# A change to a kernel

A Trainium2 kernel in raw Bass. Each change is traced through the code before it is run; then its result is given, and at the end why.

## The inputs

From the reference program:

~~~python
kernel_name = 'mk_cond_resid_d2_seqx_r8_08b205'
~~~

The reference program's inputs, by name, type and shape:

~~~text
x: float32 [128, 32, 256]
cond_2048: float32 [128, 256]
L0_cond_W_emb: float32 [256, 512]
L0_cond_b_emb: float32 [512]
L0_cond_g_norm: float32 [256]
L0_cond_W_qkv: float32 [256, 768]
L0_cond_g_q: float32 [16]
L0_cond_g_k: float32 [16]
L0_cond_W_out: float32 [256, 256]
L1_cond_W_ih: float32 [256, 768]
L1_cond_W_hh: float32 [256, 768]
L1_cond_b_ih: float32 [768]
L1_cond_b_hh: float32 [768]
~~~

## The kernel

This version passes the check below. Parts that the changes do not touch are left out, as marked.

~~~python
from contextlib import ExitStack
import concourse.bass as bass
from concourse import mybir
F32 = mybir.dt.float32
F32R = mybir.dt.float32r
ALU = mybir.AluOpType
ACT = mybir.ActivationFunctionType
AX_X = mybir.AxisListType.X
P = 128
B, T, D = 128, 32, 256
HEADS, DH = 16, 16
KC = D // P
GB = P // T
NG = B // GB
HC = HEADS // KC
PB = 32
# ... lines 17 to 19 left out
VW = DH + 1
# ... lines 21 to 24 left out
PE_X2T, PE_V, PE_S, PE_PV, PE_QKT, PE_OUT, PE_XT, PE_QK = 11, 4, 7, 8, 5, 10, 2, 3
ACT_LN, ACT_V, ACT_X2T, ACT_QKT, ACT_EXP, ACT_SQX, ACT_SQK, ACT_OT, ACT_XN, ACT_XHAT = 1, 4, 11, 5, 7, 0, 3, 9, 2, 1
DVE_QKN, DVE_SS, DVE_OT, DVE_MAX, DVE_RCP, DVE_XMOD, DVE_RES, DVE_O, DVE_PT = 4, 3, 8, 6, 7, 1, 9, 7, 6
POOL_XN, POOL_KEYS, POOL_OT, POOL_XLO, POOL_NEWTON = 3, 6, 10, 3, 1
# ... lines 29 to 33 left out
FIRST_LOOPED = 12
FIRST_SPREAD = 7
def adaptive_attention_gru(
    nc: bass.Bass, x, cond, w_emb, b_emb, g_norm, w_qkv, g_q, g_k, w_out, w_ih, w_hh, b_ih, b_hh, out,
):
    ctx = ExitStack()
    with ctx:
        def sb(name, shape, dt=F32):
            return ctx.enter_context(nc.sbuf_tensor(name, shape, dt))
        def bank(name):
            return ctx.enter_context(nc.psum_tensor(name, [P, BANK], F32))
        def sem(name):
            return ctx.enter_context(nc.semaphore(name))
        ident = sb("ident", [P, P])
        stage_w = sb("stage_w", [P, KC, 3 * D])
        stage_wo = sb("stage_wo", [P, KC, D])
        w_emb_sb = sb("w_emb_sb", [P, KC, 2 * D])
        w_hh_sb = sb("w_hh_sb", [P, KC, 3 * D])
        wqkv_hi = sb("wqkv_hi", [P, KC, 3 * D], F32R)
        wqkv_lo = sb("wqkv_lo", [P, KC, 3 * D], F32R)
        wo_parts = sb("wo_parts", [P, 2, KC, D], F32R)
        wo_hi, wo_lo = wo_parts[:, 0, :, :], wo_parts[:, 1, :, :]
        pair_hi = wo_parts
        wih_hi = sb("wih_hi", [P, KC, 3 * D], F32R)
        wih_lo = sb("wih_lo", [P, KC, 3 * D], F32R)
        vec_rows = sb("vec_rows", [8, P])
        vec_cols = sb("vec_cols", [P, 8])
# ... lines 61 to 68 stand in the diff
        parity = sb("parity", [P, 2])
        gqk_parity = sb("gqk_parity", [P, 2])
        mod_scale = sb("mod_scale", [P, KC, NG, GB])
        mod_shift = sb("mod_shift", [P, KC, NG, GB])
        condT = sb("condT", [P, KC, B])
        h = sb("h", [P, 4, D])
        hT_hi = sb("hT_hi", [P, KC, B], F32R)
        hT_lo = sb("hT_lo", [P, KC, B], F32R)
        x2_rows = w_emb_sb[:, :, :].rearrange("p c (s d) -> p (c s) d", s=2)
# ... lines 78 to 83 stand in the diff
        xn_hi = sb("xn_hi", [P, 2, D], F32R)
        xn_lo = sb("xn_lo", [P, 2, D], F32R)
        NS = 2 * HEADS + 1
# ... lines 87 to 91 left out
        newton_a = sb("newton_a", [P, 2, NS])
        newton_b = sb("newton_b", [P, 2, NS])
        rs = sb("rs", [P, 2, NS])
# ... lines 95 to 102 stand in the diff
        k_masked = operands[:, KD:KD + KM].rearrange("p (s r f) -> p s r f", s=2, r=2)
        v_rows = sb("v_rows", [P, 2, HEADS, VW])
        v_diag = sb("v_diag", [P, 4, GB, HEADS, VW])
        row_max = sb("row_max", [P, 2, HEADS])
        logits = sb("logits", [P, 2, HEADS * T])
        probsT = sb("probsT", [P, 2, HEADS, T])
# ... lines 109 to 111 left out
        oT_hi = sb("oT_hi", [P, 2, D], F32R)
        oT_lo = sb("oT_lo", [P, 2, D], F32R)
        x2 = sb("x2", [P, 4, D])
        x2T = sb("x2T", [P, KC * T * B])
        pair_lo = sb("pair_lo", [P, 2, KC, 2 * B], F32R)
        taken = [0]
        def gru_tile(*shape):
            n = 1
            for size in shape:
# ... lines 121 to 123 left out
            names = " ".join("abc"[:len(shape)])
            sizes = {k: v for k, v in zip("abc", shape)}
# ... lines 126 to 128 left out
        p_s = ctx.enter_context(nc.psum_tensor("bank3", [P, 2 * BANK], F32))
        p_o = bank("bank5")
        p_qk2 = ctx.enter_context(nc.psum_tensor("bank6", [P, 2 * BANK], F32))
# ... lines 132 to 144 left out
        ih_loaded = sem("ih_loaded")
        hh_loaded = sem("hh_loaded")
# ... lines 147 to 161 left out
        wqk_ready = sem("wqk_ready")
        wv_hi_ready = sem("wv_hi_ready")
        wv_ready = sem("wv_ready")
        wo_sum = sem("wo_sum")
        wo_hi_ready = sem("wo_hi_ready")
        wo_ready = sem("wo_ready")
        wih_hi_ready = sem("wih_hi_ready")
# ... lines 169 to 175 stand in the diff
        threes_ready = sem("threes_ready")
        first_ss = sem("first_ss")
        first_norm = sem("first_norm")
# ... lines 179 to 193 left out
        qkn_ready = sem("qkn_ready")
# ... lines 195 to 205 left out
        logits_ready = sem("logits_ready")
# ... lines 207 to 210 left out
        o_ready = sem("o_ready")
        oT_ready = sem("oT_ready")
        oT_hi_ready = sem("oT_hi_ready")
        oT_lo_ready = sem("oT_lo_ready")
        w_ps = sem("w_ps")
        x2_ready = sem("x2_ready")
# ... lines 217 to 227 left out
        h_ready = [sem(f"h_ready{c}") for c in range(KC)]
        hT_ps = [sem(f"hT_ps{c}") for c in range(KC)]
        hi_ready = [sem(f"hi_ready{c}") for c in range(KC)]
        lo_ready = [sem(f"lo_ready{c}") for c in range(KC)]
        pair_hi_ready = sem("pair_hi_ready")
        pair_lo_ready = sem("pair_lo_ready")
        y_ready = sem("y_ready")
# ... lines 235 to 237 left out
        x2_loaded = [sem(f"x2_loaded{i}") for i in range(4)]
        out_done = [sem(f"out_done{s}") for s in range(4)]
        def group(base, u, lag, count=NG):
            g = base + (u - lag)
            if isinstance(g, int) and not 0 <= g < count:
                return None
            return g
        def later(g, n):
            return not isinstance(g, int) or g >= n
        def spread(g, slot, parts):
            return (g - slot) * (8 * parts) + 16 * parts
        def pipeline(eng, body, last):
            for i in range(FIRST_LOOPED):
                body(i - i % UNROLL, i % UNROLL)
            with eng.Fori(FIRST_LOOPED // UNROLL, NG // UNROLL) as q:
                for u in range(UNROLL):
# ... lines 254 to 261 stand in the diff
            return min(g + n, NG) if isinstance(g, int) else g + n
        def norm_item(base, u, lag):
            n = group(base, u, lag, NG + LAG_QK)
            return None if isinstance(n, int) and n < LAG_QK else n
        def norm_columns(n):
            return 0, (NS - 1 if isinstance(n, int) and not FIRST_NORMED <= n < NG else NS)
        rz_banks = [p.rearrange("p (c f) -> p c f", c=KC)[:, :, 0:2 * P] for p in (p_qk2[:, :], p_s[:, :])]
        n_banks = [p_qkT, p_o]
        hT_banks = [p_xTw[:, 0:P], p_vx2[:, 0:P]]
        def pair_index(base, n):
            return (base // 4) * 2 + n if isinstance(base, int) else turn[0] * 2 + n
        def has_pair(base, n):
            return not isinstance(base, int) or base // 2 + n < T // 2
# ... lines 275 to 277 left out
        def gru_steps(eng, body):
            for s in range(4):
                body(0, s)
            with eng.Fori(1, T // 4 - 1) as q:
# ... lines 282 to 284 left out
            for s in range(4):
                body(T - 4, s)
        block = ctx.enter_context(nc.Block())
        @block.sync
        def _(sp):
            x_groups = x.rearrange("(g b) t d -> (b t) g d", b=GB)
            qkv_chunks = w_qkv.rearrange("(c p) n -> p c n", p=P)
            def load_x(lo, hi, loaded):
                sp.dma_start(x_in[:, lo:hi, 0:D], x_groups[:, lo:hi, :]).then_inc(loaded, 16)
            sp.dma_start(cond_sb[:, :], cond).then_inc(cond_loaded, 16)
            load_x(0, FIRST_PAIR, x_first_loaded)
            for row, vector in ((0, b_emb), (4, g_norm)):
                n = vector.shape[0] // P
                sp.dma_start(vec_rows[row:row + n, :], vector.rearrange("(n p) -> n p", p=P)).then_inc(vec_loaded, 16)
            sp.dma_start(stage_w[:, 1, 0:2 * D], qkv_chunks[:, 1, 0:2 * D]).then_inc(qk_loaded[1], 16)
            for row, gain in ((6, g_q), (7, g_k)):
                sp.dma_start(vec_rows[row:row + 1, :].rearrange("o (h d) -> o h d", d=DH),
                             gain.unsqueeze(0).unsqueeze(0).broadcast_to([1, HC, DH])).then_inc(vec_loaded, 16)
            load_x(FIRST_PAIR, 4, x_loaded[0])
            sp.wait_ge(qk_loaded[0], 16)
            sp.wait_ge(qk_loaded[1], 16)
            sp.dma_start(stage_w[:, :, 2 * D:3 * D], qkv_chunks[:, :, 2 * D:3 * D]).then_inc(wv_loaded, 16)
            load_x(4, 8, x_loaded[1])
# ... lines 308 to 317 stand in the diff
                sp.wait_ge(v_ready, v + 1)
                for b in range(GB):
                    rows = slice(T * b, T * b + T)
                    sp.dma_start(v_diag[rows, place, b, :, :].rearrange("p h f -> p (h f)"),
                                 v_rows[rows, slot, :, :].rearrange("p h f -> p (h f)"))\
                      .then_inc(v_diag_ready[slot], 16)
            def place_keys(g, slot):
                sp.wait_ge(k_masked_ready, g + 1)
                for i, (first, count) in enumerate(KEY_STRIPS):
                    rows = slice(PB * first, PB * (first + count))
                    sp.dma_start(k_diag[rows, slot, i % 2, :, :, :].rearrange("p r j k -> p (r j k)"),
                                 k_masked[rows, slot, :, :].rearrange("p r f -> p (r f)"))\
                      .then_inc(k_diag_ready[slot], 16)
            def body(base, u):
                g = group(base, u, SP_KEYS)
                if g is not None:
                    place_keys(g, (u - SP_KEYS) % 2)
                v = group(base, u, SP_V)
                if v is not None:
# ... lines 337 to 349 stand in the diff
            def load_rows(t, s):
                sp.dma_start(x2_rows[:, s, :], out[:, t, :]).then_inc(x2_loaded[s], 16)
            def store_rows(t, s):
                sp.wait_ge(y_ready, t + 1)
                sp.dma_start(out[:, t, :], x2_rows[:, s, :]).then_inc(out_done[s], 16)
            def rows(q, s):
                store_rows(q * 4 + s, s)
                if later(q, 1) or s >= 2:
                    sp.wait_ge(out_done[(s + 2) % 4], 16 * q + (16 if s >= 2 else 0))
# ... lines 359 to 361 left out
            for s in range(4):
                rows(0, s)
            with sp.Fori(1, T // 4 - 1) as q:
                for s in range(4):
                    rows(q, s)
            for s in range(2):
                rows(T // 4 - 1, s)
            store_rows(T - 2, 2)
            sp.wait_ge(last_y_ready[0], 1)
            sp.dma_start(out[:, T - 1, 0:P], x2_rows[:, 3, 0:P]).then_inc(out_done[3], 16)
            for s, done in enumerate(out_done):
                sp.wait_ge(done, 16 * (T // 4) + (16 if s == 3 else 0))
        @block.gpsimd
        def _(pool):
# ... lines 376 to 379 left out
            pool.memset(x_in[:, :, D:D + 1], (4.0 * RMS_EPS) ** 0.5 / SUM_SCALE_X).then_inc(eps_ready, 1)
# ... lines 381 to 390 left out
            def shift(g, slot):
# ... lines 392 to 396 left out
                pool.tensor_tensor(xn[:, slot, :].rearrange("p (c b t) -> p c b t", c=KC, b=GB),
                                   xmod[:, slot, :].rearrange("p (c b t) -> p c b t", c=KC, b=GB),
                                   mod_shift[:, :, g, :].unsqueeze(3).broadcast_to([P, KC, GB, T]),
                                   ALU.add).then_inc(xn_ready, 1)
# ... lines 401 to 425 left out
            def body(base, u):
# ... lines 427 to 432 left out
                o = group(base, u, POOL_OT)
                if o is not None:
                    attention_low_part(o, (u - POOL_OT) % 2)
                g = group(base, u, POOL_XLO)
                if g is not None:
                    input_low_part(g, (u - POOL_XLO) % 2)
                if turn_is(base, u, POOL_XLO):
                    second_norms()
# ... lines 441 to 460 stand in the diff
            pool.wait_ge(threes_ready, 1)
            pool.wait_ge(ones_ready, 2)
            def second_norms():
# ... lines 464 to 473 left out
            pipeline(pool, body, NG - 1 + POOL_OT)
            pool.wait_ge(x2T_ready, NG)
# ... lines 476 to 483 left out
            def step(base, s):
                t = base + s
                for c in range(KC):
# ... lines 487 to 504 stand in the diff
            act.dma_start(w_emb_sb[:, :, :], w_emb.rearrange("(c p) n -> p c n", p=P)).then_inc(emb_loaded, 16)
            act.dma_start(stage_w[:, 0, 0:2 * D], w_qkv.rearrange("(c p) n -> p c n", p=P)[:, 0, 0:2 * D])\
               .then_inc(qk_loaded[0], 16)
            act.preload_act_table_set("natural_log_exp_and_others")
            act.wait_ge(condT_ps, 1)
            act.copy(condT[:, :, :], p_w.rearrange("p (c b) -> p c b", c=KC)).then_inc(condT_ready, 1)
            def first_squares(lo, hi):
                for n in range(lo, hi):
                    if n >= 1:
                        act.wait_ge(ssx_ready, n)
                    act.activation(square_x[:, :], x_in[:, n, :], ACT.Square, scale=SUM_SCALE_X,
# ... lines 516 to 526 left out
            act.copy(vec_cols[:, :], p_o[:, 0:8]).then_inc(vec_cols_ready, 1)
            def projection_weights(c):
                act.wait_ge(qk_loaded[c], 16)
                act.copy(wqkv_hi[:, c, 0:2 * D], stage_w[:, c, 0:2 * D]).then_inc(wqk_hi_ready, 1)
# ... lines 531 to 536 left out
                act.activation(norm_first[:, 2, second], norm_first[:, 0, second], ACT.Ln).then_inc(ln_ready, LAG_QK)
                act.wait_ge(ln_ready, LAG_QK)
                act.activation(norm_first[:, 3, second], norm_first[:, 2, second], ACT.Exp, scale=-0.5)\
                   .then_inc(rs0_ready, LAG_QK)
# ... lines 541 to 560 stand in the diff
                if hi == NS:
                    act.wait_ge(ssx_ready, n + 1)
                act.activation(ln_ms[:, nslot, lo:hi], ss[:, nslot, lo:hi], ACT.Ln).then_inc(ln_ready, 1)
                act.wait_ge(ln_ready, n + 1)
                act.activation(rs0[:, nslot, lo:hi], ln_ms[:, nslot, lo:hi], ACT.Exp,
                               scale=-0.5).then_inc(rs0_ready, 1)
            def values(v, slot):
# ... lines 568 to 572 left out
                act.copy(v_rows[:, slot, :, 0:DH], p_v.rearrange("p (h d) -> p h d", h=HEADS)).then_inc(v_ready, 1)
            def result(d):
                act.wait_ge(x2T_ps, d + 1)
                act.copy(x2T[:, :].rearrange("p (c t g b) -> p c t g b", c=KC, t=T, b=GB)[:, :, :, d, :],
                         p_x2T.rearrange("p (c b t) -> p c t b", c=KC, b=GB)).then_inc(x2T_ready, 1)
            out_groups = out.rearrange("(g b) t d -> (b t) g d", b=GB)
            def store_results(o, slot):
                act.wait_ge(x2_ready, o + 1)
                groups = out_groups[:, bass.ds(o - 1, 2), :] if not isinstance(o, int) else out_groups[:, o - 1:o + 1, :]
                act.dma_start(groups, x2[:, slot - 1:slot + 1, :]).then_inc(x2_stored[slot // 2], 16)
            def queries_keys(g, slot):
# ... lines 584 to 587 left out
                act.copy(qkT[:, slot, :], p_qkT[:, :]).then_inc(qkT_ready, 1)
            def exponentials(g, slot):
                act.wait_ge(logits_ready, g + 1)
                act.activation(logits[:, slot, :], logits[:, slot, :], ACT.Exp).then_inc(probs_ready, 1)
            def input_squares(n, nslot):
                if isinstance(n, int):
                    if n % 4 == 0:
                        act.wait_ge(x_loaded[n // 4], 16)
                    if n == FIRST_LOOPED - 1:
                        for loaded in x_loaded[FIRST_LOOPED // 4:]:
                            act.wait_ge(loaded, 16)
# ... lines 599 to 615 left out
            def input_high_part(m, slot):
# ... lines 617 to 619 left out
                act.copy(xn_hi[:, slot, :], xn[:, slot, :]).then_inc(xn_hi_ready, 1)
# ... lines 621 to 632 left out
            def body(base, u):
# ... lines 634 to 644 left out
                if turn_is(base, u, NG + ACT_QKT):
# ... lines 646 to 649 left out
                g = group(base, u, ACT_EXP)
                if g is not None:
                    exponentials(g, (u - ACT_EXP) % 2)
# ... lines 653 to 658 left out
                g = group(base, u, ACT_OT)
                if g is not None:
                    attention_high_part(g, (u - ACT_OT) % 2)
# ... lines 662 to 665 left out
                if n is not None and not turn_is(base, u, ACT_XHAT + 1):
                    scaled_input(n, (u - ACT_XHAT) % 2)
                if turn_is(base, u, ACT_XHAT):
# ... lines 669 to 687 stand in the diff
                e = s % 2
                if later(t, 1):
                    for c in range(KC):
# ... lines 691 to 697 stand in the diff
                def update_gate(c):
                    act.activation(z_g[:, c, :], rz_banks[e][:, c, P:2 * P], ACT.Sigmoid).then_inc(z_ready[c], 1)
                def new_gate(c):
# ... lines 701 to 710 left out
            act.dma_start(out[:, T - 1, P:D], x2_rows[:, 3, P:D]).then_inc(out_done[3], 16)
        @block.vector
        def _(dve):
            dve.memset(operands[:, 0:KD], 0.0).then_inc(k_diag_clear, 1)
            dve.wait_ge(ident_ready, 1)
            dve.tensor_reduce(head_rows[:, :], ident[:, :].rearrange("p (h d) -> p h d", d=DH),
                              AX_X, ALU.add).then_inc(parity_step, 1)
            dve.wait_ge(parity_step, 1)
            dve.tensor_reduce(parity[:, :], head_rows[:, :].rearrange("p (n r) -> p r n", r=2),
                              AX_X, ALU.add).then_inc(parity_step, 1)
            dve.wait_ge(threes_ready, 1)
# ... lines 722 to 730 left out
            def modulation():
                dve.wait_ge(vec_cols_ready, 1)
                dve.tensor_scalar(bemb1[:, :], bemb[:, 0:KC], 1.0, None, ALU.add).then_inc(vec_ready, 1)
                dve.wait_ge(emb_ps, 1)
                dve.wait_ge(vec_ready, 1)
                for c in range(KC):
                    last = dve.tensor_scalar(mod_scale[:, c, :, :].rearrange("p g b -> p (g b)"),
                                             p_s[:, c * B:c * B + B], bemb1[:, c:c + 1], gnorm[:, c:c + 1],
                                             ALU.add, ALU.mult)
                last.then_inc(scale_ready, 1)
            def shifts_and_gains():
                for c in range(KC):
                    last = dve.tensor_scalar(mod_shift[:, c, :, :].rearrange("p g b -> p (g b)"),
                                             p_s[:, (KC + c) * B:(KC + c) * B + B], bemb[:, KC + c:KC + c + 1], None,
                                             ALU.add)
                last.then_inc(mod_ready, 1)
# ... lines 747 to 753 left out
            def projection_weights(c):
                dve.wait_ge(wqk_hi_ready, c + 1)
                dve.tensor_tensor(wqkv_lo[:, c, 0:2 * D], stage_w[:, c, 0:2 * D], wqkv_hi[:, c, 0:2 * D].bitcast(F32),
                                  ALU.subtract).then_inc(wqk_ready, 1)
            def value_weights():
                dve.wait_ge(wv_hi_ready, 1)
                dve.tensor_tensor(wqkv_lo[:, :, 2 * D:3 * D], stage_w[:, :, 2 * D:3 * D],
                                  wqkv_hi[:, :, 2 * D:3 * D].bitcast(F32), ALU.subtract).then_inc(wv_ready, 1)
            def output_weights():
                dve.wait_ge(wo_loaded, 16)
                dve.wait_ge(ident_ready, 1)
                for c in range(KC):
                    last = dve.tensor_tensor(stage_wo[:, c, c * P:c * P + P], stage_wo[:, c, c * P:c * P + P],
                                             ident[:, :], ALU.add)
                last.then_inc(wo_sum, 1)
                dve.wait_ge(wo_sum, 1)
                dve.tensor_copy(wo_hi[:, :, :], stage_wo[:, :, :]).then_inc(wo_hi_ready, 1)
# ... lines 771 to 783 stand in the diff
                                  ALU.subtract).then_inc(wih_ready, 1)
            def normalized(g, slot, nslot):
                dve.wait_ge(rs_ready, g + LAG_QK + 1)
                if later(g, 2):
                    dve.wait_ge(qkT_ps, g - 1)
                dve.tensor_tensor(qkn[:, slot, :].rearrange("p (h d) -> p h d", d=DH),
                                  p_qk[slot][:, :].rearrange("p (h d) -> p h d", d=DH),
                                  rs[:, nslot, 0:2 * HEADS].unsqueeze(2).broadcast_to([P, 2 * HEADS, DH]),
                                  ALU.mult).then_inc(qkn_ready, 1)
            def sums_of_squares(g, nslot):
                dve.wait_ge(sq_ready, g + 1)
                dve.tensor_reduce(ss[:, nslot, 0:2 * HEADS], square_qk[:, :, :],
                                  AX_X, ALU.add).then_inc(ssqk_ready, 1)
            def attention_transposed(o, slot):
                dve.wait_ge(o_ready, o + 1)
# ... lines 799 to 805 left out
            def shifted_scores(g, slot):
# ... lines 807 to 809 left out
                dve.tensor_tensor(logits[:, slot, :].rearrange("p (i h k) -> p i h k", i=2, k=T), s_heads,
                                  row_max[:, slot, :].rearrange("p (i h) -> p i h", i=2).unsqueeze(3)
                                  .broadcast_to([P, 2, HEADS // 2, T]),
                                  ALU.subtract).then_inc(logits_ready, 1)
# ... lines 814 to 817 left out
            def attention_output(o, slot):
                dve.wait_ge(inv_ready, o + 1)
                dve.tensor_tensor(o_sb[:, slot, :].rearrange("p (n d) -> p n d", d=DH), o_heads[:, :, 0:DH],
                                  inv_sum[:, slot, :].unsqueeze(2).broadcast_to([P, HEADS, DH]),
                                  ALU.mult).then_inc(o_ready, 1)
# ... lines 823 to 832 left out
            def residual(o, slot):
# ... lines 834 to 837 left out
                dve.tensor_tensor(x2[:, slot, :], p_w, x_in[:, o, 0:D], ALU.add).then_inc(x2_ready, 1)
# ... lines 839 to 844 left out
            def body(base, u):
# ... lines 846 to 862 left out
                if g is not None:
                    modulated(g, (u - DVE_XMOD) % 2)
                o = group(base, u, DVE_RES)
# ... lines 866 to 875 stand in the diff
                g = group(base, u, DVE_PT)
                if g is not None:
                    probs_transposed(g, (u - DVE_PT) % 2)
                if turn_is(base, u, 0):
                    modulation()
                if turn_is(base, u, DVE_XMOD):
                    shifts_and_gains()
                if turn_is(base, u, DVE_XMOD + 1):
                    value_weights()
                if turn_is(base, u, 5):
                    output_weights()
            pipeline(dve, body, NG - 1 + DVE_RES)
# ... lines 888 to 893 stand in the diff
                hn, xn_gate = n_banks[e][:, 0:D], n_banks[e][:, D:2 * D]
                last = isinstance(t, int) and t == T - 1
                def cols(c):
# ... lines 897 to 902 left out
                def new_input(c):
                    dve.wait_ge(rh_ready[c], t + 1)
                    dve.tensor_tensor(npre[:, c, :], xn_gate[:, cols(c)], rh[:, c, :], ALU.add)\
# ... lines 906 to 910 left out
                def new_state(c):
                    dve.wait_ge(zn_ready[c], t + 1)
                    dve.wait_ge(zh_ready[c], t + 1)
                    if c == 0 and later(t, 4):
                        dve.wait_ge(y_ready, t - 3)
                    dve.tensor_tensor(h[:, s, cols(c)], zh[:, c, :], zn[:, c, :], ALU.subtract)\
                       .then_inc(h_ready[c], 1)
                def low_state(c):
                    dve.wait_ge(hi_ready[c], t + 2)
                    dve.tensor_tensor(hT_lo[:, c, :], hT_banks[c], hT_hi[:, c, :].bitcast(F32),
                                      ALU.subtract).then_inc(lo_ready[c], 1)
                def last_output(c):
                    dve.wait_ge(h_ready[c], T)
                    if c == 0:
                        dve.wait_ge(x2_loaded[3], 16 * (T // 4))
                    dve.tensor_tensor(x2_rows[:, 3, cols(c)], h[:, 3, cols(c)], x2_rows[:, 3, cols(c)],
                                      ALU.add).then_inc(last_y_ready[c], 1)
# ... lines 928 to 934 left out
                if last:
                    last_output(0)
                new_state(1)
                if last:
                    last_output(1)
                    return
# ... lines 941 to 947 stand in the diff
            def products(dst, hi, lo, whi, wlo, start=True):
                terms = [(a[c], w[c]) for c in range(KC) for a, w in ((hi, whi), (hi, wlo), (lo, whi))]
                for i, (a, w) in enumerate(terms):
                    last = pe.matmul(dst, a, w, start=start and i == 0, stop=i == len(terms) - 1,
                                     skip_group_check=True)
                return last
            def keep_busy(tile, count):
                for _ in range(count):
# ... lines 956 to 959 left out
            for c in range(KC):
                last = pe.transpose(p_w[:, c * B:c * B + B], cond_sb[:, c * P:c * P + P], ident[:, :])
            last.then_inc(condT_ps, 1)
# ... lines 963 to 965 left out
            for m in range(2 * KC):
                for c in range(KC):
                    last = pe.matmul(p_s[:, m * B:m * B + B], w_emb_sb[:, c, m * P:m * P + P], condT[:, c, :],
                                     start=c == 0, stop=c == KC - 1)
            last.then_inc(emb_ps, 1)
# ... lines 971 to 973 left out
            def projection_input(slot):
                return ([xn_hi[:, slot, c * P:c * P + P] for c in range(KC)],
                        [xn_lo[:, slot, c * P:c * P + P] for c in range(KC)])
            def gate_columns(weights, k, block):
                if block == "n":
                    return weights[:, k, 2 * D:3 * D]
                return weights[:, k, 0:2 * D].rearrange("p (g c a) -> p c g a", g=2, c=KC)[:, block]
            def add_product(dst, moved, weights, k, block):
                if block != "n":
                    dst = dst.rearrange("p (g a) -> p g a", g=2)
                return pe.matmul(dst, moved, gate_columns(weights, k, block), start=False, stop=True,
                                 skip_group_check=True)
            def state_block(e, block):
                return n_banks[e][:, 0:D] if block == "n" else rz_banks[e][:, block, :]
            def input_block(e, block):
                return n_banks[e][:, D:2 * D] if block == "n" else rz_banks[e][:, block, :]
            def state_high(e, block, k):
                add_product(state_block(e, block), hT_hi[:, k, :], wqkv_hi, k, block)
                return add_product(state_block(e, block), hT_hi[:, k, :], wqkv_lo, k, block)
            def state_low(e, block, k):
                return add_product(state_block(e, block), hT_lo[:, k, :], wqkv_hi, k, block)
# ... lines 995 to 1013 stand in the diff
                for i, (x_part, w_part) in enumerate(terms):
                    for signal, count in ready[i]:
                        pe.wait_ge(signal, count)
                    for c in range(KC):
                        last = pe.matmul(p_qk[0][:, :], x_part[:, 0, c * P:c * P + P], w_part[:, c, 0:2 * D],
                                         start=i + c == 0, stop=i + c == len(terms), skip_group_check=True)
                last.then_inc(qk_ps, 1)
            def query_key_products(g, slot):
                if isinstance(g, int) and g == 0:
# ... lines 1023 to 1025 left out
                if later(g, 2):
                    pe.wait_ge(qkn_ready, g - 1)
                hi, lo = projection_input(slot)
                products(p_qk[slot][:, :], hi, lo, [wqkv_hi[:, c, 0:2 * D] for c in range(KC)],
                         [wqkv_lo[:, c, 0:2 * D] for c in range(KC)]).then_inc(qk_ps, 1)
            def value_projection(g, slot):
                if isinstance(g, int) and g == 0:
                    pe.wait_ge(wv_ready, 1)
# ... lines 1034 to 1036 left out
                products(p_v, hi, lo, [wqkv_hi[:, c, 2 * D:3 * D] for c in range(KC)],
                         [wqkv_lo[:, c, 2 * D:3 * D] for c in range(KC)]).then_inc(v_ps, 1)
            def input_transposes(g, slot):
# ... lines 1040 to 1042 left out
                for c in range(KC):
                    last = pe.transpose(p_xT[:, c * P:c * P + P], xhat[:, slot, c * P:c * P + P], ident[:, :])
                last.then_inc(xT_ps, 1)
            def result_transposes(d, slot):
                pe.wait_ge(x2_ready, d + 1)
# ... lines 1048 to 1050 left out
                for c in range(KC):
                    last = pe.transpose(p_x2T[:, c * P:c * P + P], x2[:, slot, c * P:c * P + P], ident[:, :])
                last.then_inc(x2T_ps, 1)
            def query_key_transposes(g, slot):
                pe.wait_ge(qkn_ready, g + 1)
                if later(g, 1):
                    pe.wait_ge(qkT_ready, g)
                for m in range(2 * KC):
                    last = pe.transpose(p_qkT[:, m * P:m * P + P], qkn[:, slot, m * P:m * P + P], ident[:, :])
                last.then_inc(qkT_ps, 1)
            def scores(g, slot):
                pe.wait_ge(k_diag_ready[slot], spread(g, slot, len(KEY_STRIPS)))
                if later(g, 1):
                    pe.wait_ge(logits_ready, g)
                pe.sem_inc(scores_clear, 1)
                for c in range(KC):
                    for b in range(GB):
                        for i in range(2):
                            rows = slice(2 * PB * i, 2 * PB * i + 2 * PB)
                            last = pe.matmul(s_tiles[i][T * b:T * b + T, c * P:c * P + P]
# ... lines 1071 to 1073 left out
                last.then_inc(s_ps, 1)
            def attention_products(g, slot, place):
                pe.wait_ge(probsT_ready, g + 1)
                pe.wait_ge(v_diag_ready[slot], spread(g, slot, GB))
                if later(g, 1):
                    pe.wait_ge(o_ready, g)
                for hq in range(HEADS // 4):
                    for j in range(4):
# ... lines 1082 to 1084 left out
                        dst = p_o[32 * j:32 * j + 32, 0:GB * HEADS // 4 * VW]\
                            .rearrange("p (b n f) -> p b n f", b=GB, f=VW)[:, :, hq, :]
                        last = pe.matmul(dst, probsT[:, slot, column, :], v_diag[:, place, :, head, :],
                                         start=True, stop=True)
                last.then_inc(o_ps, 1)
            def output_projection(g, slot):
                pe.wait_ge(oT_lo_ready, g + 1)
                pe.wait_ge(xmod_ready, capped(g, PE_OUT - PE_XT))
                if isinstance(g, int) and g == 0:
                    pe.wait_ge(wo_ready, 1)
                if later(g, 1):
                    pe.wait_ge(x2_ready, g)
# ... lines 1097 to 1100 left out
            def body(base, u):
                if turn_is(base, u, PE_QK):
# ... lines 1103 to 1115 left out
                g = group(base, u, PE_QKT)
                if g is not None:
                    query_key_transposes(g, (u - PE_QKT) % 2)
                g = group(base, u, PE_OUT)
                if g is not None:
                    output_projection(g, (u - PE_OUT) % 2)
                g = group(base, u, PE_XT)
                if g is not None:
                    input_transposes(g, (u - PE_XT) % 2)
                if turn_is(base, u, PE_QK):
                    keep_busy(p_qk[1], 9)
# ... lines 1127 to 1155 stand in the diff
                for k in range(KC):
                    for term in range(2):
                        input_term(0, 0, block, k, term)
            pe.wait_ge(pair_lo_ready, 1)
            for block, done in zip(blocks, (rz_ps[0], n_ps, rz_ps[1])):
                for k in range(KC):
                    last = input_term(0, 0, block, k, 2)
                last.then_inc(done, 1)
            def step(base, s):
                t = base + s
                e, pair_slot = s % 2, s // 2
                if isinstance(t, int) and t == 0:
                    return
# ... lines 1169 to 1176 stand in the diff
                    input_term(e, pair_slot, block, k, term)
                turned(0)
                for block, k, term in inputs[FIRST_INPUTS:]:
                    input_term(e, pair_slot, block, k, term)
                turned(1)
                pe.wait_ge(hi_ready[0], t + 1)
                state_high(e, 0, 0)
                state_high(e, "n", 0)
                pe.wait_ge(lo_ready[0], t + 1)
                state_low(e, 0, 0)
                state_low(e, "n", 0)
                pe.wait_ge(hi_ready[1], t + 1)
                state_high(e, 0, 1)
                state_high(e, "n", 1)
                pe.wait_ge(lo_ready[1], t + 1)
                state_low(e, 0, 1).then_inc(rz_ps[0], 1)
                state_low(e, "n", 1).then_inc(n_ps, 1)
                for k in range(KC):
                    state_high(e, 1, k)
                    last = state_low(e, 1, k)
                last.then_inc(rz_ps[1], 1)
# ... lines 1198 to 1200 left out
_OUTS = [((B, T, D), 'float32')]
# ... lines 1202 to 1212 left out
    for i, (shape, dtype) in enumerate(_OUTS):
# ... lines 1214 to 1218 left out
~~~

## The check

Each version is built for the chip and then run in the instruction-level simulator with its race detector on. The run must end, and the outputs must be finite and agree with the reference within bounds. A version can fail by a data race, a semaphore race, a deadlock, NaN or inf, wrong values, a read of memory that it has not written, or a refusal by the build. The simulator fills memory that was never written with NaN and refuses most reads of bytes that still belong to an earlier tile.

## Change 1, to the kernel above

~~~diff
--- before.py
+++ after.py
@@ -61,8 +61,6 @@
         bemb = vec_cols[:, 0:4]
         gnorm = vec_cols[:, 4:6]
         gq_col, gk_col = vec_cols[:, 6:7], vec_cols[:, 7:8]
-        bias_row = sb("bias_row", [1, 2, 3 * D])
-        ones_row = sb("ones_row", [1, P])
         bemb1 = sb("bemb1", [P, KC])
         gqk = sb("gqk", [P, 1])
         head_rows = sb("head_rows", [P, P // DH])
@@ -78,6 +76,9 @@
         cond_sb = h[:, 3, :]
         x_in = sb("x_in", [P, NG, D + 1])
         square_x = sb("square_x", [P, D + 1])
+        biases = x_in[:, 0:6, :].rearrange("p g d -> p (g d)")[:, 0:6 * D].rearrange("p (i f) -> p i f", i=2)
+        bias_n = biases[:, :, 2 * D:3 * D]
+        bias_rz = x_in[:, 6:8, :].rearrange("p g d -> p (g d)")[:, 0:2 * D].rearrange("p (c f) -> p c f", c=KC)
         xhat = sb("xhat", [P, 2, D])
         xmod = sb("xmod", [P, 2, D])
         xn = sb("xn", [P, 2, D])
@@ -95,8 +96,6 @@
         norm_first = sb("norm_first", [P, 7, FIRST_NORMED])
         qkn = sb("qkn", [P, 2, 2 * D])
         qkT = sb("qkT", [P, 2, 2 * D])
-        bias_rz = qkn[:, 0, :].rearrange("p (c f) -> p c f", c=KC)
-        bias_n = qkn[:, 1, :]
         KD, KM = 2 * 2 * 2 * D, 2 * 2 * D
         operands = sb("operands", [P, 14 * D])
         k_diag = operands[:, 0:KD].rearrange("p (s n r j k) -> p s n r j k", s=2, n=2, r=2, k=T)
@@ -169,7 +168,8 @@
         wih_ready = sem("wih_ready")
         whh_hi_ready = sem("whh_hi_ready")
         whh_lo_ready = sem("whh_lo_ready")
-        bias_ps = sem("bias_ps")
+        bias_ready = sem("bias_ready")
+        gates_clear = [sem(f"gates_clear{e}") for e in range(2)]
         bias_loaded = sem("bias_loaded")
         rz_set = sem("rz_set")
         n_set = sem("n_set")
@@ -254,8 +254,6 @@
                     body(q * UNROLL, u)
             for i in range(NG, last + 1):
                 body(i - i % UNROLL, i % UNROLL)
-        def capped_set(t):
-            return max(t, 1) if isinstance(t, int) else t
         def turn_is(base, u, number):
             return isinstance(base, int) and base + u == number
         def capped(g, n):
@@ -308,10 +306,6 @@
             sp.dma_start(stage_wo[:, :, :], w_out.rearrange("(c p) n -> p c n", p=P)).then_inc(wo_loaded, 16)
             for i in range(2, FIRST_SPREAD):
                 load_x(4 * i, 4 * i + 4, x_loaded[i])
-            def input_gate_weights():
-                sp.wait_ge(wqk_ready, KC)
-                sp.wait_ge(wv_ready, 1)
-                sp.dma_start(stage_w[:, :, :], w_ih.rearrange("(c p) n -> p c n", p=P)).then_inc(ih_loaded, 16)
             sp.wait_ge(k_diag_clear, 1)
             sp.wait_ge(ones_ready, 2)
             def place_values(v, slot, place):
@@ -337,13 +331,6 @@
                     place_values(v, (u - SP_V) % 2, (u - SP_V) % 4)
                 if turn_is(base, u, SP_V):
                     load_x(4 * FIRST_SPREAD, NG, x_loaded[FIRST_SPREAD])
-                if turn_is(base, u, NG):
-                    input_gate_weights()
-                if turn_is(base, u, NG + 1):
-                    sp.dma_start(w_hh_sb[:, :, :], w_hh.rearrange("(c p) n -> p c n", p=P)).then_inc(hh_loaded, 16)
-                if turn_is(base, u, NG + 2):
-                    for i, vector in enumerate((b_ih, b_hh)):
-                        sp.dma_start(bias_row[:, i, :], vector.unsqueeze(0)).then_inc(bias_loaded, 16)
             pipeline(sp, body, NG - 1 + max(SP_V, SP_KEYS))
             for stored in x2_stored:
                 sp.wait_ge(stored, 16 * (NG // 4))
@@ -441,20 +428,24 @@
                 n = norm_item(base, u, POOL_NEWTON)
                 if n is not None:
                     newton(n, (u - POOL_NEWTON) % 2)
-                if turn_is(base, u, NG - 3 + POOL_OT):
-                    state_weights(0, 0)
-                if turn_is(base, u, NG - 2 + POOL_OT):
-                    state_weights(0, 1)
-                if turn_is(base, u, NG - 1 + POOL_OT):
-                    state_weights(1, 0)
-                    state_weights(1, 1)
+                for i in range(2 * KC):
+                    if turn_is(base, u, NG + POOL_XLO + 3 + i):
+                        state_weights(i // 2, i % 2)
+                if turn_is(base, u, NG + POOL_XLO):
+                    summed_biases()
+            def summed_biases():
+                pool.wait_ge(bias_loaded, 32)
+                for c in range(KC):
+                    last = pool.tensor_tensor(bias_rz[:, c, :].rearrange("p (g a) -> p g a", g=2),
+                                              *(biases[:, i, 0:2 * D].rearrange("p (g c a) -> p c g a", g=2, c=KC)[:, c]
+                                                for i in range(2)), ALU.add)
+                last.then_inc(bias_ready, 1)
             def state_weights(k, half):
                 cols = slice(half * 3 * P, half * 3 * P + 3 * P)
-                pool.wait_ge(whh_hi_ready, 1)
+                pool.wait_ge(whh_hi_ready, k + 1)
                 pool.tensor_tensor(wqkv_lo[:, k, cols], w_hh_sb[:, k, cols], wqkv_hi[:, k, cols].bitcast(F32),
                                    ALU.subtract).then_inc(whh_lo_ready, 1)
             pool.memset(threes[:, :], 3.0).then_inc(threes_ready, 1)
-            pool.memset(ones_row[:, :], 1.0).then_inc(threes_ready, 1)
             pool.memset(square_qk[:, :, DH:DH + 1], 4.0 * RMS_EPS).then_inc(eps_ready, 1)
             pool.memset(v_rows[:, :, :, DH:VW], 1.0).then_inc(ones_ready, 1)
             pool.memset(v_diag[:, :, :, :, :], 0.0).then_inc(ones_ready, 1)
@@ -487,18 +478,18 @@
                     pool.wait_ge(z_ready[c], t + 1)
                     pool.tensor_tensor(zh[:, c, :], z_g[:, c, :], h[:, (s + 3) % 4, c * P:c * P + P],
                                        ALU.mult).then_inc(zh_ready[c], 1)
+                if isinstance(t, int) and t == T - 1:
+                    return
+                pool.wait_ge(h_ready[0], t + 1)
+                pool.wait_ge(h_ready[1], t + 1)
+                pool.wait_ge(x2_loaded[s], 4 * base + 16)
+                pool.tensor_tensor(x2_rows[:, s, :], h[:, s, :], x2_rows[:, s, :], ALU.add).then_inc(y_ready, 1)
                 pair = (s + 3) // 2
                 if s == 0 or has_pair(base, pair):
                     if s % 2 == 0:
                         low_pair(pair_index(base, pair), pair % 2)
                     else:
                         high_pair(pair_index(base, pair), pair % 2)
-                if isinstance(t, int) and t == T - 1:
-                    return
-                pool.wait_ge(h_ready[0], t + 1)
-                pool.wait_ge(h_ready[1], t + 1)
-                pool.wait_ge(x2_loaded[s], 4 * base + 16)
-                pool.tensor_tensor(x2_rows[:, s, :], h[:, s, :], x2_rows[:, s, :], ALU.add).then_inc(y_ready, 1)
             gru_steps(pool, step)
         @block.scalar
         def _(act):
@@ -541,20 +532,29 @@
             def value_weights():
                 act.wait_ge(wv_loaded, 16)
                 act.copy(wqkv_hi[:, :, 2 * D:3 * D], stage_w[:, :, 2 * D:3 * D]).then_inc(wv_hi_ready, 1)
+            def load_gate_weights(i):
+                if i < KC:
+                    act.wait_ge(wqk_ready, KC)
+                    act.wait_ge(wv_ready, 1)
+                source, staged, loaded = ((w_ih, stage_w, ih_loaded), (w_hh, w_hh_sb, hh_loaded))[i // KC]
+                act.dma_start(staged[:, i % KC, :], source[(i % KC) * P:(i % KC) * P + P, :]).then_inc(loaded, 16)
             def gate_weights():
-                act.wait_ge(ih_loaded, 16)
+                act.wait_ge(ih_loaded, 16 * KC)
                 act.copy(wih_hi[:, :, :], stage_w[:, :, :]).then_inc(wih_hi_ready, 1)
-            def state_weights():
-                act.wait_ge(hh_loaded, 16)
+            def state_weights(k):
+                act.wait_ge(hh_loaded, 16 * KC)
                 act.wait_ge(qk_ps, NG)
                 act.wait_ge(v_ps, NG)
-                act.copy(wqkv_hi[:, :, :], w_hh_sb[:, :, :]).then_inc(whh_hi_ready, 1)
+                act.copy(wqkv_hi[:, k, :], w_hh_sb[:, k, :]).then_inc(whh_hi_ready, 1)
+            def load_biases():
+                act.wait_ge(x2_ready, 8)
+                for i, vector in enumerate((b_hh, b_ih)):
+                    act.dma_start(biases[:, i, :], vector.unsqueeze(0).broadcast_to([P, 3 * D])).then_inc(bias_loaded, 16)
             def first_state():
                 for c in range(KC):
                     act.copy(hT_hi[:, c, :], condT[:, c, :]).then_inc(hi_ready[c], 1)
-            def kept_bias():
-                act.wait_ge(bias_ps, 1)
-                act.copy(bias_rz[:, :, :], rz_banks[0]).then_inc(rz_set, 1)
+            def set_gates(e):
+                act.copy(rz_banks[e], bias_rz[:, :, :]).then_inc(rz_set, 1)
             def roots(n, nslot):
                 lo, hi = norm_columns(n)
                 act.wait_ge(ssqk_ready, n - LAG_QK + 1)
@@ -669,19 +669,29 @@
                     scaled_input(1, 1)
                     projection_weights(1)
                     second_norms()
+                for i in range(2 * KC):
+                    if turn_is(base, u, FIRST_LOOPED - 2 * KC + i):
+                        load_gate_weights(i)
                 if turn_is(base, u, ACT_XN):
                     value_weights()
-                if turn_is(base, u, NG - 1 + ACT_EXP):
-                    state_weights()
-                if turn_is(base, u, NG - 1 + ACT_OT):
+                if turn_is(base, u, NG):
+                    load_biases()
+                for k in range(KC):
+                    if turn_is(base, u, NG + ACT_V + k):
+                        state_weights(k)
+                if turn_is(base, u, NG - 2 + ACT_OT):
                     first_state()
-                    kept_bias()
+                    act.wait_ge(bias_ready, 1)
+                    act.wait_ge(gates_clear[0], 1)
+                    set_gates(0)
             pipeline(act, body, NG - 1 + ACT_X2T)
             act.wait_ge(x2T_ready, NG)
             def split_pair(u, slot):
                 act.copy(pair_hi[:, slot, :, :], x2T_pair(u)).then_inc(pair_hi_ready, 1)
             split_pair(0, 0)
             act.preload_act_table(ACT.Sigmoid)
+            act.wait_ge(gates_clear[1], 1)
+            set_gates(1)
             split_pair(1, 1)
             def step(base, s):
                 t = base + s
@@ -691,7 +701,7 @@
                         act.wait_ge(hT_ps[c], t)
                         act.copy(hT_hi[:, c, :], hT_banks[c]).then_inc(hi_ready[c], 1)
                     if not (isinstance(t, int) and t == T - 1):
-                        act.copy(rz_banks[1 - e], bias_rz[:, :, :]).then_inc(rz_set, 1)
+                        set_gates(1 - e)
                 def reset_gate(c):
                     act.wait_ge(rz_ps[c], t + 1)
                     act.activation(r_g[:, c, :], rz_banks[e][:, c, 0:P], ACT.Sigmoid).then_inc(r_ready[c], 1)
@@ -771,13 +781,16 @@
                 dve.wait_ge(wo_hi_ready, 1)
                 dve.tensor_tensor(wo_lo[:, :, :], stage_wo[:, :, :], wo_hi[:, :, :].bitcast(F32),
                                   ALU.subtract).then_inc(wo_ready, 1)
+            def set_new_gate(e):
+                dve.tensor_copy(n_banks[e].rearrange("p (i f) -> p i f", i=2), bias_n).then_inc(n_set, 1)
             def first_state():
-                dve.wait_ge(bias_ps, 1)
-                dve.tensor_copy(bias_n[:, :], n_banks[0][:, :]).then_inc(n_set, 1)
                 for c in range(KC):
                     dve.wait_ge(hi_ready[c], 1)
                     dve.tensor_tensor(hT_lo[:, c, :], condT[:, c, :], hT_hi[:, c, :].bitcast(F32),
                                       ALU.subtract).then_inc(lo_ready[c], 1)
+                dve.wait_ge(bias_loaded, 32)
+                dve.wait_ge(gates_clear[0], 1)
+                set_new_gate(0)
             def gate_weights(c):
                 dve.wait_ge(wih_hi_ready, 1)
                 dve.tensor_tensor(wih_lo[:, c, :], stage_w[:, c, :], wih_hi[:, c, :].bitcast(F32),
@@ -866,10 +879,10 @@
                 if o is not None:
                     residual(o, (u - DVE_RES) % 4)
                 if turn_is(base, u, NG - 2 + DVE_RES):
+                    first_state()
                     gate_weights(0)
                 if turn_is(base, u, NG - 1 + DVE_RES):
                     gate_weights(1)
-                    first_state()
                 o = group(base, u, DVE_O)
                 if o is not None:
                     attention_output(o, (u - DVE_O) % 2)
@@ -888,6 +901,8 @@
             dve.wait_ge(pair_hi_ready, 1)
             dve.tensor_tensor(pair_lo[:, 0, :, :], x2T_pair(0), pair_hi[:, 0, :, :].bitcast(F32),
                               ALU.subtract).then_inc(pair_lo_ready, 1)
+            dve.wait_ge(gates_clear[1], 1)
+            set_new_gate(1)
             def step(base, s):
                 t = base + s
                 e = s % 2
@@ -941,7 +956,7 @@
                 for c in range(KC):
                     low_state(c)
                 if not (isinstance(t, int) and t + 2 >= T):
-                    dve.tensor_copy(n_banks[e][:, :], bias_n[:, :]).then_inc(n_set, 1)
+                    set_new_gate(e)
             gru_steps(dve, step)
         @block.tensor
         def _(pe):
@@ -995,19 +1010,14 @@
             def input_term(e, pair_slot, block, k, term):
                 part, weights = ((pair_hi, wih_hi), (pair_hi, wih_lo), (pair_lo, wih_hi))[term]
                 return add_product(input_block(e, block), part[:, pair_slot, k, e * B:e * B + B], weights, k, block)
-            def set_biases(e):
-                pe.wait_ge(bias_loaded, 32)
-                pe.wait_ge(threes_ready, 2)
-                rows = [bias_row[:, i, 0:2 * D].rearrange("p (g c a) -> p c g a", g=2, c=KC) for i in range(2)]
-                for c in range(KC):
-                    for i in range(2):
-                        pe.matmul(rz_banks[e][:, c, :].rearrange("p (g a) -> p g a", g=2), ones_row[:, :], rows[i][:, c],
-                                  start=i == 0, stop=i == 1, skip_group_check=True)
-            def set_new_biases(e):
-                pe.matmul(n_banks[e][:, 0:D], ones_row[:, :], bias_row[:, 1, 2 * D:3 * D], start=True, stop=True,
-                          skip_group_check=True)
-                return pe.matmul(n_banks[e][:, D:2 * D], ones_row[:, :], bias_row[:, 0, 2 * D:3 * D], start=False,
-                                 stop=True, skip_group_check=True)
+            def unread_products(tiles, count):
+                for i in range(count):
+                    dst = tiles[i % len(tiles)]
+                    last = pe.matmul(dst, xn_hi[:, 1, 0:P], xn_lo[:, :, :].rearrange("p s f -> p (s f)")[:, 0:dst.shape[1]],
+                                     start=True, stop=True)
+                return last
+            def clear_gates(e):
+                return unread_products([rz_banks[e][:, 0, :], rz_banks[e][:, 1, :], n_banks[e][:, :]], 3)
             def first_query_key_products():
                 terms = [(xn_hi, wqkv_hi), (xn_hi, wqkv_lo), (xn_lo, wqkv_hi)]
                 ready = [((xn_hi_ready, 1), (wqk_hi_ready, KC)), ((wqk_ready, KC),), ((xn_lo_ready, 1),)]
@@ -1127,29 +1137,37 @@
                 g = group(base, u, PE_QK)
                 if g is not None:
                     query_key_products(g, (u - PE_QK) % 2)
+                if turn_is(base, u, NG - 1 + PE_QKT):
+                    pe.wait_ge(qkn_ready, NG - 1)
+                    unread_products([rz_banks[0][:, 0, :]], 6)
                 if turn_is(base, u, NG + PE_QKT):
                     pe.wait_ge(qkn_ready, NG)
+                    unread_products([rz_banks[0][:, 0, :], rz_banks[0][:, 1, :]], 6)
+                if turn_is(base, u, NG + 1 + PE_QKT):
                     pe.wait_ge(qkT_ready, NG)
-                    set_biases(0)
-                    set_new_biases(0).then_inc(bias_ps, 1)
-                if turn_is(base, u, NG - 1 + PE_OUT):
-                    pe.wait_ge(logits_ready, NG)
-                    pe.wait_ge(o_ready, NG)
-                    set_biases(1)
-                    set_new_biases(1)
+                    unread_products([rz_banks[0][:, 0, :], rz_banks[0][:, 1, :]], 3)
+                    clear_gates(0).then_inc(gates_clear[0], 1)
+                if turn_is(base, u, NG + 3 + PE_QKT):
+                    pe.wait_ge(rz_set, 1)
+                    pe.wait_ge(n_set, 1)
+                    for k in range(KC):
+                        pe.wait_ge(lo_ready[k], 1)
+                        for block in blocks:
+                            state_low(0, block, k)
+                if turn_is(base, u, NG + 4 + PE_QKT):
+                    state_high_terms(wqkv_hi)
+            blocks = (0, "n", 1)
+            def state_high_terms(weights):
+                for k in range(KC):
+                    for block in blocks:
+                        add_product(state_block(0, block), hT_hi[:, k, :], weights, k, block)
             pipeline(pe, body, NG - 1 + PE_X2T)
-            blocks = (0, "n", 1)
-            pe.wait_ge(rz_set, 1)
-            pe.wait_ge(n_set, 1)
-            for k in range(KC):
-                pe.wait_ge(hi_ready[k], 1)
-                pe.wait_ge(lo_ready[k], 1)
-                for block in blocks:
-                    state_low(0, block, k)
             pe.wait_ge(whh_lo_ready, 4)
-            for k in range(KC):
-                for block in blocks:
-                    state_high(0, block, k)
+            state_high_terms(wqkv_lo)
+            pe.wait_ge(logits_ready, NG)
+            pe.wait_ge(o_ready, NG)
+            unread_products([rz_banks[1][:, 0, :], rz_banks[1][:, 1, :]], 5)
+            clear_gates(1).then_inc(gates_clear[1], 1)
             pe.wait_ge(pair_hi_ready, 1)
             pe.wait_ge(wih_ready, KC)
             for block in blocks:
@@ -1169,8 +1187,8 @@
                 def turned(c):
                     pe.wait_ge(h_ready[c], t)
                     pe.transpose(hT_banks[c], h[:, (s + 3) % 4, c * P:c * P + P], ident[:, :]).then_inc(hT_ps[c], 1)
-                pe.wait_ge(rz_set, capped_set(t))
-                pe.wait_ge(n_set, capped_set(t))
+                pe.wait_ge(rz_set, t + 1)
+                pe.wait_ge(n_set, t + 1)
                 pe.wait_ge(pair_lo_ready, pair_index(base, pair_slot) + 1)
                 inputs = [(block, k, term) for block in blocks for k in range(KC) for term in range(3)]
                 for block, k, term in inputs[:FIRST_INPUTS]:
~~~

### Trace

1. The hunks, in order.
   - `bias_row` and `ones_row` go.
   - `biases`, `bias_n` and `bias_rz` become views of `x_in` groups 0..7, no longer of `qkn`.
   - `bias_ps` goes; `bias_ready` and two `gates_clear` semaphores arrive; `capped_set` goes.
   - SP loses the w_ih, w_hh and bias loads.
   - Pool gets `summed_biases` and earlier `state_weights`, loses the `ones_row` memset, and in the GRU step moves the `y_ready` add before the pair work.
   - ACT gets four weight loads, `load_biases`, per-k `state_weights` and `set_gates`.
   - DVE gets `set_new_gate` and an earlier `first_state`.
   - PE loses the bias matmuls and gets `unread_products`, `clear_gates` and earlier state terms.
   - The step waits on `rz_set` and `n_set` become `t + 1`.

2. Shapes. P=128, T=32, D=256, GB=4, NG=32, KC=2. A row of `x_in` groups 0..5 has 6*257=1542 elements; `biases` takes 1536 as [2,768]. `bias_rz` starts at 1542 and takes 512, ending at 2054, below group 8 at 2056. No residual with o >= 8 is touched.

3. Does a late reader of `x_in` 0..7 meet the bias DMA? `load_biases` runs at ACT turn 32 and first does `act.wait_ge(x2_ready, 8)`, so residuals 0..7, which read `x_in[:, o, 0:D]`, are finished. The squares and the scaled input of those groups lie upstream of the same residuals. Pool's write to `bias_rz` waits for `bias_loaded` 32, both DMAs complete, and inherits the order. That closes it.

4. Values. The DMA order is `(b_hh, b_ih)`, so i=0 is b_hh. `bias_n` puts b_hh into columns 0:D (`hn`) and b_ih into D:2D (`xn_gate`), as `state_block` and `input_block` expect. The rz sum uses `"p (g c a) -> p c g a"` and writes (g a) per c, the layout of `rz_banks[e][:, c, :]`. GpSimd sees only SBUF operands. Its two adds carry one increment on the last; each core works through them in order, and completion needs all cores.

5. Early weight loads at ACT turns 8..11. i=0 and i=1 write `stage_w` after `wqk_ready` 2 and `wv_ready` 1, the DVE subtracts that read `stage_w` last; the ACT copies precede those through `wqk_hi_ready` and `wv_hi_ready`. i=2 and i=3 fill `w_hh_sb`, a buffer of its own in the printed lines. The consumers wait for `16 * KC` = 32, the full count. Left-out lines could alias `w_hh_sb` or have `keep_busy` read `stage_w`; the printed ones do not.

6. PE dummy products. At turn 36, `qkn_ready` 31 means group 30, in slot 0 (bank 6), has been consumed; group 31 sits in bank 7, which is not touched. Turn 37 waits for 32 and uses both banks. Turn 38 waits for `qkT_ready` 32, then `clear_gates(0)` writes 256 columns of banks 6 and 7 and all 512 of `p_qkT`. The operands `xn_hi` slot 1 and `xn_lo` are final since query/key products 31 at turn 34. Each output stays within one bank.

7. Will matmuls without start add to data written by ACT and DVE? The Trainium skill says those engines leave the written bits alone, and that a matmul without the first flag adds where the bit is set. `clear_gates` starts with start=True and sets the bits of exactly the columns later used: 0:256 of each rz bank and 0:512 of the n bank. `set_gates` and `set_new_gate` then replace the junk in full. Later accumulation lands on the biases.

8. Bank conflicts. ACT and DVE wait for `gates_clear[0]` before writing; PE returns at turn 40 after `rz_set` 1 and `n_set` 1. For e=1, PE waits for `logits_ready` 32 and `o_ready` 32, clears, and increments `gates_clear[1]`; step 1 waits for count 2. No PE access falls between clear and set.

9. Does the new order deadlock?
   - ACT's `first_state` is at turn 39 and needs Pool's turn 35 and PE's turn 38. PE turn 38 needs attention products 30 and scores 31, all fed by earlier ACT turns.
   - DVE turn 39 runs residual(30) before `first_state`. That residual needs PE `output_projection(30)` at PE turn 40, which stands before the turn-40 gate block in the body. The projection needs `oT_lo` 31 from Pool turn 40, and so ACT `attention_high_part(30)` at turn 39, which precedes ACT's `first_state`.
   - Pool's `state_weights` at turns 38..41 wait for ACT's `state_weights` copies of turns 36 and 37, whose own waits are for `hh_loaded`, `qk_ps` and `v_ps`.
   
   The PE gate block then waits on DVE and ACT turn 39, both reachable.

10. Does `state_low` at turn 40 see w_hh? Its `wqkv_hi` comes from ACT turns 36 and 37; `rz_set` comes from ACT turn 39, later on the same FIFO engine. The overwritten projection weights were last read under `qk_ps` and `v_ps` 32, which ACT waited for. The `wqkv_lo` terms follow `whh_lo_ready` 4, matching four Pool increments at 38, 39, 40 and 41. Terms lo·hi, hi·hi and hi·lo are each issued once for step 0.

11. Counts. `rz_set` is 2 after setup; ACT step t (1..30) adds one for step t+1. Step 1 needs 2, step 2 needs 3, and step 31 needs 32 = 2+30. `n_set` is 2 after setup; DVE step t (0..29) adds one for step t+2. Step 2 needs 3, and step 31 needs 32. Each has a single incrementing engine. `threes_ready` now reaches 1, and the printed waits ask for 1.

12. Pool's reordering. At s=0 Pool waits for `h_ready` 1, adds the residual, then makes low pair 1, first needed by PE step 2. At s=2 low pair 2 follows h of step 2 and serves step 4. In the middle, s=3 and the next s=0 make pair 3 for step 6. The state of each step needs no pair made after it. At t=31, `has_pair(28, 3)` gives 17 < 16, false, so the earlier return skips nothing.

13. After the pipeline: ACT does `split_pair(0, 0)`, then waits for `gates_clear[1]`. PE gives that after `whh_lo_ready`, `logits_ready` and `o_ready`, before its own `pair_hi_ready` wait. DVE issues pair-low before its `gates_clear[1]` wait, so PE's `pair_lo_ready` is met. No cycle forms.

14. Builder question: `n_banks[e].rearrange(...)` is called on `p_o`, a PSUM tensor taken without `[:, :]`. The notation `tensor.rearrange` on a tensor is a documented form; no printed line refuses it, and a little doubt remains.

15. Forecast: the riskiest new access is the bias DMA into `x_in` groups still used by residuals, closed by `act.wait_ge(x2_ready, 8)`. The gate banks are closed by `gates_clear` and the set counts. No fault follows from the printed lines, so a pass is expected.

Verdict before the run: it passes the check (chance of passing: 80 in 100).

### Result

The version passed the check.

## Why change 1 passed

A near version failed with a data race:

~~~text
RaceCondition: Single-core race (core 0)
WRITE(oT_hi) without proper synchronization with prior op READ(oT_hi) which is PE instruction #1787, but this WRITE is only synchronized with PE instructions through #1775.
Prior Instruction I-3882 :  PE Matmult out=[dt.float32@bank6_set:[[1024, 128], [1, 256]]] in=[dt.float32r@wo_parts_set:[[1024, 128], [1, 256]], dt.float32r@oT_hi_set+256:[[512, 128], [1, 128]]] start_tensor_calc=True stop_tensor_calc=True tile_size=(128, 128) tile_position=(0, 0) 
[cut]
~~~

From that version to this one:

~~~diff
--- before.py
+++ after.py
@@ -1014,5 +1014,5 @@
                 for i in range(count):
                     dst = tiles[i % len(tiles)]
-                    last = pe.matmul(dst, oT_hi[:, 1, 0:P], wo_parts[:, 0, :, :].rearrange("p c f -> p (c f)")[:, 0:dst.shape[1]],
+                    last = pe.matmul(dst, xn_hi[:, 1, 0:P], xn_lo[:, :, :].rearrange("p s f -> p (s f)")[:, 0:dst.shape[1]],
                                      start=True, stop=True)
                 return last
~~~

The easiest place to break is what the dummy matmuls read. `unread_products` writes results that nobody reads, but its operands are real buffers, and a later writer must be ordered after those reads.

The passing line reads `xn_hi[:, 1, 0:P]` and both slots of `xn_lo`. Their last groups, 30 and 31, are written by ACT at turns 32 and 33 (`ACT_XN` = 2) and by Pool at turns 33 and 34 (`POOL_XLO` = 3). The dummies start at turn 36, `NG - 1 + PE_QKT`, so no write follows. The value projection of group 31, at turn 35, is the last real reader.

The near version read `oT_hi[:, 1, 0:P]` and `wo_parts` instead. `oT_hi` slot 1 is still rotating: ACT writes it for group 27 at turn 36, for group 29 at turn 38 and for group 31 at turn 40, and no printed wait orders the dummies of PE turn 36 against the write for group 27. The message names a dummy as prior reader: output `bank6_set` with 256 columns, operand `oT_hi_set+256`, PE #1787. The write was ordered only through #1775. The write fits the one for group 27; the message does not name the group.

The deciding rule comes from the message: a write by one engine must be synchronized with every earlier read of the same bytes by another engine, those of dummy products included. The chip was not run.

The trace in hindsight. Step 6 decided it: "The operands `xn_hi` slot 1 and `xn_lo` are final since query/key products 31 at turn 34". The code bears this out, with the dummies beginning at turn 36. 

Step 15 put the risk in the bias DMA, whereas the near version broke at the dummy operands.

The pass settles step 14's doubt about `rearrange` on `p_o`. In the simulator it also settles step 5's doubt about `w_hh_sb` and `keep_busy`. Steps 3, 5 and 6 rested partly on left-out lines: the input readers, aliases and the `xn_lo` writer.

To carry over. When dummy matmuls are added to keep PE busy, check their input operands for later writers as well as their output banks: an unread result still leaves a read that the next write of that buffer must wait for.
